# A change to a kernel

A Trainium2 kernel in raw Bass. Each change is traced through the code before it is run; then its result is given, and at the end why.

## The inputs

From the reference program:

~~~python
kernel_name = 'mk_decoder_preln_d2_seqx_r4_9524b0'
~~~

The reference program's inputs, by name, type and shape:

~~~text
x: float32 [2, 1024, 256]
ctx_1024: float32 [2, 64, 256]
mask_1x1xSxS2_bk0: bool [1, 1, 1024, 64]
mask_Bx1x1xS2_bf1: bool [2, 1, 1, 64]
L0_attn_Wq: float32 [256, 256]
L0_attn_Wk: float32 [256, 256]
L0_attn_Wv: float32 [256, 256]
L0_attn_Wo: float32 [256, 256]
L0_attn_quadrant_weights: float32 [4]
L0_xattn_Wq: float32 [256, 256]
L0_xattn_bq: float32 [256]
L0_xattn_Wk: float32 [256, 256]
L0_xattn_bk: float32 [256]
L0_xattn_Wv: float32 [256, 256]
L0_xattn_bv: float32 [256]
L0_xattn_Wo: float32 [256, 256]
L0_xattn_bo: float32 [256]
L0_ffn_router_weight: float32 [8, 256]
L0_ffn_ff_pre_act_weight: float32 [8, 1024, 256]
L0_ffn_gate_weight: float32 [8, 1024, 256]
L0_ffn_ff_post_act_weight: float32 [8, 256, 1024]
L1_attn_WQ: float32 [16, 16, 256]
L1_attn_WK: float32 [16, 16, 256]
L1_attn_WV: float32 [16, 16, 256]
L1_attn_WO: float32 [256, 256]
L1_attn_gamma: float32 [256]
L1_attn_beta: float32 [256]
L1_xattn_Wq: float32 [256, 256]
L1_xattn_bq: float32 [256]
L1_xattn_Wk: float32 [256, 256]
L1_xattn_bk: float32 [256]
L1_xattn_Wv: float32 [256, 256]
L1_xattn_bv: float32 [256]
L1_xattn_Wo: float32 [256, 256]
L1_xattn_bo: float32 [256]
L1_ffn_gate_w: float32 [256, 8]
L1_ffn_gate_b: float32 [8]
L1_ffn_w1: float32 [8, 256, 1024]
L1_ffn_b1: float32 [8, 1024]
L1_ffn_w2: float32 [8, 1024, 256]
L1_ffn_b2: float32 [8, 256]
~~~

## The kernel

This version passes the check below. Parts that the changes do not touch are left out, as marked.

~~~python
from contextlib import ExitStack, contextmanager
import numpy as np
import concourse.bass as bass
from concourse import mybir
F32 = mybir.dt.float32
BF16 = mybir.dt.bfloat16
I32 = mybir.dt.int32
U32 = mybir.dt.uint32
U8 = mybir.dt.uint8
ALU = mybir.AluOpType
ACT = mybir.ActivationFunctionType
AX = mybir.AxisListType
P = 128
B, S, D, H, DH = 2, 1024, 256, 16, 16
# ... lines 15 to 17 left out
NX = 40
TB = S // P
# ... lines 20 to 23 left out
CAP = 640
# ... lines 25 to 27 left out
    def __init__(self, sem, per=1):
        self.sem, self.per, self.base = sem, per, LAG * per
    def upto(self, step, n=None):
        return self.base + self.per * step + (self.per if n is None else n)
class Chain:
    def __init__(self, eng, sem):
        self.eng, self.sem, self.n, self.loop = eng, sem, 0, None
# ... lines 35 to 46 left out
def decoder(nc, x_in, ctxT, mask0, mask1, w, out):
    ctx = ExitStack()
    with ctx:
# ... lines 50 to 60 left out
        ps = ctx.enter_context(nc.psum_tensor("ps", [P, 8, 512], F32))
# ... lines 62 to 83 left out
        mask_u8 = sb("mask_u8", [P, TB, SC], U8)
# ... lines 85 to 93 left out
        first = sb("first", [P, E])
# ... lines 95 to 115 left out
        zrow = sb("zrow", [P, D])
        before_e = sb("before_e", [P, E, E])
        tile_no = sb("tile_no", [P, NX])
# ... lines 119 to 122 left out
        ex = sb("ex", [P, NX, E])
        exf = sb("exf", [P, NX])
        exi = sb("exi", [P, NX], I32)
        chain_dve = sem("chain_dve")
# ... lines 127 to 145 left out
        V_all = sbA("V_all", [P, B, H, TB, 32])
        QS = sbA("QS", [P, 4, S], BF16)
        KS = sbA("KS", [P, 4, S], BF16)
        VS = sbA("VS", [P, 4, TB, 32])
        Osb = sbA("Osb", [P, 512])
        mx = sbA("mx", [P, 2, TB])
        mneg = sbA("mneg", [P, 2, TB])
        mpart = sbA("mpart", [P, 2, 3, TB], BF16)
        mrow = sbA("mrow", [24, 2, P], BF16)
# ... lines 155 to 172 left out
        h_mt = sig("h_mt")
        h_mc = sig("h_mc")
        h_st = sig("h_st", 16)
        h_e = sig("h_e", 16)
        h_pv = sig("h_pv", 16)
        h_ev = sig("h_ev")
        h_fin = sig("h_fin")
        h_no = sig("h_no")
# ... lines 181 to 190 left out
        mask_no = sbX("mask_no", [P, TB, SC], U8)
# ... lines 192 to 203 left out
        x_ld = sem("x_ld")
# ... lines 205 to 232 left out
        xs0 = dram("xs0", [E * CAP, D])
        ys0 = dram("ys0", [E * CAP, D])
        xs1 = dram("xs1", [NX * P, D])
        ys1 = dram("ys1", [NX * P, D])
# ... lines 237 to 257 left out
        turns = behind(2, TB, DH // 2)
# ... lines 259 to 334 left out
        g_z = sem("g_z")
# ... lines 336 to 353 left out
        def load(eng, dst, src):
            eng.dma_start(dst, src).then_inc(loaded, 16)
# ... lines 356 to 371 left out
                ins = v.bn_aggr(mv[:, t, :], stats[:, t, :])
            c(ins)
            rsqrt(v, c, nv[:, :, t0:t1], mv[:, t0:t1, 1], LN_EPS)
        def norm_rows(v, out_, t):
            return v.tensor_scalar(out_, xr[:, bass.ds(t, 1), :].rearrange("p a d -> p (a d)"),
                                   mv[:, bass.ds(t, 1), 0:1].rearrange("p a b -> p (a b)"),
                                   nv[:, 0, bass.ds(t, 1)], ALU.subtract, ALU.mult)
        def ln_rows(v, u, s, xn_sig, tr_sig):
            v.wait_ge(tr_sig.sem, tr_sig.upto(u - 2))
            for j in range(2):
                ins = norm_rows(v, xn[:, s, j, :], 2 * u + j)
            ins.then_inc(xn_sig.sem, 1)
        def rsqrt(v, c, n4, var, eps):
            y, a, e, g = (n4[:, i] for i in range(4))
            c(v.tensor_scalar(e, var, float(eps), None, ALU.add))
            c(v.tensor_scalar(a.bitcast(I32), e.bitcast(I32), 1, None, ALU.logical_shift_right))
            c(v.tensor_scalar(y.bitcast(I32), a.bitcast(I32), -1.0, float(0x5F3759DF), ALU.mult, ALU.add))
            for _ in range(3):
                c(v.tensor_tensor(a, y, y, ALU.mult))
                c(v.scalar_tensor_tensor(out=g, in0=a, scalar=-0.5, in1=e, op0=ALU.mult, op1=ALU.mult))
                c(v.scalar_tensor_tensor(out=y, in0=g, scalar=1.5, in1=y, op0=ALU.add, op1=ALU.mult))
        POOL_LINKS = 11
        def newton(v, c, n4):
            y, a, e, g = (n4[:, i] for i in range(4))
            for i in range(3):
                c(v.tensor_tensor(a, y, y, ALU.mult))
                c(v.tensor_tensor(g, a, e, ALU.mult))
                c(v.tensor_tensor(a, g, three_halves[:], ALU.add))
                if i < 2:
                    c(v.tensor_tensor(y, y, a, ALU.mult))
        def transpose_rows(pe, u, s, bank, xn_sig, xt_sig, tr_sig):
            pe.wait_ge(xn_sig.sem, xn_sig.upto(u))
            pe.wait_ge(xt_sig.sem, xt_sig.upto(u - 2))
            for k in range(KC):
                for j in range(2):
                    ins = pe.transpose(ps[:, bank, (2 * k + j) * P:(2 * k + j + 1) * P],
                                       xn[:, s, j, k * P:(k + 1) * P], ident[:])
            ins.then_inc(tr_sig.sem, 1)
# ... lines 410 to 418 stand in the diff
            ld(bk[:], xname(layer, "bk"))
            ld(bv[:], xname(layer, "bv").partition_broadcast(P))
            ld(bo[:], xname(layer, "bo").partition_broadcast(P))
            ld(rw[:], chunked(w["L0_ffn_router_weight"] if layer == 0 else w["L1_ffn_gate_w"]))
            ld(rb[:], w["L1_ffn_gate_b"].partition_broadcast(P))
            if layer == 0:
                cv = ctxT.rearrange("(k p) (b s) -> p k b s", p=P, b=B)
                ld(ctxs[:], ctxT.rearrange("(k p) s -> p k s", p=P))
                for b in range(B):
                    for e in range(2):
                        ld(ctx2[:, b, :, e, :], cv[:, :, b, :])
                ld(woA[:], chunked(w["L0_attn_Wo"]))
                ld(hmask[:], w["c_hmask"])
                ld(halves[:], w["c_halves"])
                ld(mask_u8[:], mask0.rearrange("a b (t p) s -> p (a b t) s", p=P))
            else:
                sp.dma_start(mask1_u8[:], mask1.rearrange("b x y s -> (b x y s)").partition_broadcast(P))\
                  .then_inc(x_m1, 16)
        def sp_cross(sp, layer):
            if layer == 0:
                def rows_in(u, s):
                    sp.wait_ge(x_t[0].sem, x_t[0].upto(u - 2))
                    sp.dma_start((orow, orow2)[s][:], O_all[:, bass.ds(2 * u, 2), :]).then_inc(x_or[s].sem, 16)
                def mask_in(u, s):
                    sp.wait_ge(x_sm.sem, x_sm.upto(u - 2))
                    sp.dma_start(mslot[:, s, :, :], mask_no[:, bass.ds((2 * u) % TB, 2), :])\
                      .then_inc(x_ms[s].sem, 16)
                for step, enable in ((rows_in, None), (mask_in, x_mk)):
                    if enable is not None:
                        sp.wait_ge(enable, 1)
                    with sp.Fori(0, NP // 2) as i:
                        for s in range(2):
                            step(2 * i + s, s)
            with sp.Fori(0, NP // 2) as i:
                for s in range(2):
                    u = 2 * i + s
                    U = u + layer * NP
                    sp.wait_ge(x_lnB.sem, x_lnB.upto(U))
# ... lines 457 to 459 left out
        def steps(layer, body, eng, chain=None, links=0):
# ... lines 461 to 475 left out
        def act_cross(act, c, layer):
# ... lines 477 to 500 left out
            def body(u, U, s, mid, first, end):
                if first:
# ... lines 503 to 507 left out
                if first:
# ... lines 509 to 523 left out
        def dve_cross(v, c, layer):
            v.wait_ge(x_ld, X_LOADS[layer])
# ... lines 526 to 536 left out
            for b in range(B):
                for m in range(KC):
                    c(v.tensor_tensor(Kbd[:, b, m, :, :],
                                      kc[:, m, b * SC:b * SC + SC].unsqueeze(1).to_broadcast([P, HG, SC]),
                                      hmask[:].unsqueeze(2).to_broadcast([P, HG, SC]), ALU.mult))
            v.wait_ge(x_ctx.sem, x_ctx.upto(layer, 2))
            for b in range(B):
                c(v.tensor_tensor(vd[:, b, :], ps[:, 4, b * 256:b * 256 + 256], bv[:], ALU.add))
                for e in range(2):
# ... lines 546 to 548 left out
                    c(v.tensor_copy(Vbd[:, b, :, e, DH:DH + 1],
                                    halves[:, e:e + 1].unsqueeze(1).to_broadcast([P, HG, 1])))
# ... lines 551 to 567 left out
            def keep_logits(u, U, s):
                v.wait_ge(x_r.sem, x_r.upto(U))
                y = ps[:, (2, 7)[s], 0:2 * E].rearrange("p (j e) -> p j e", j=2)
                b = rb[:].unsqueeze(1) if layer else zeros[:, 0:1].unsqueeze(2)
                v.tensor_tensor(lg[:, bass.ds(2 * u, 2), :], y, b.to_broadcast([P, 2, E]), ALU.add)\
                 .then_inc(x_lg.sem, 1)
            S2 = ps[:, 3:5, :].rearrange("p m (h k) -> p (m h) k", h=HG)
            def softmax(u, U, j, s):
                v.wait_ge(x_s.sem, x_s.upto(U, j + 1))
                if layer == 0:
                    v.wait_ge(x_ms[s].sem, x_ms[s].upto(half_of(u)))
                    v.memset(idle[:, 0:1], 0.0)
                    c(v.copy_predicated(out=S2, mask=mslot[:, s, j:j + 1, :].to_broadcast([P, H, SC]),
                                        data=fill0[:].unsqueeze(2).to_broadcast([P, H, SC])))
                else:
                    c(v.tensor_tensor(S2, S2, mask1_f[:, bass.ds(u // 4, 1), :].to_broadcast([P, H, SC]),
# ... lines 584 to 586 left out
                v.tensor_tensor(pr[:, j, :, :], S2, mxx[:, j, :].unsqueeze(2).to_broadcast([P, H, SC]),
                                ALU.subtract).then_inc(x_sm.sem, 1)
            def outputs(U, j):
                v.wait_ge(x_av.sem, x_av.upto(U, j + 1))
                y = ps[:, 7, 0:H * (DH + 1)].rearrange("p (h d) -> p h d", h=H)
                c(v.reciprocal(recx[:].unsqueeze(2), y[:, :, DH:DH + 1]))
                v.wait_ge(x_t[2].sem, x_t[2].upto(U - 1))
                v.tensor_tensor(orow2[:, j, :].rearrange("p (h d) -> p h d", h=H), y[:, :, 0:DH],
                                recx[:].unsqueeze(2).to_broadcast([P, H, DH]), ALU.mult)\
                 .then_inc(x_no.sem, 1)
            def residual(u, U):
                v.wait_ge(x_oB.sem, x_oB.upto(U))
                x2 = xr[:, bass.ds(2 * u, 2), :]
                c(v.tensor_tensor(x2, x2, bo[:].unsqueeze(1).to_broadcast([P, 2, D]), ALU.add))
# ... lines 601 to 605 left out
            def body(u, U, s, mid, first, end):
                if first:
# ... lines 608 to 635 left out
        def pe_cross(pe, layer):
            pe.wait_ge(x_ld, X_LOADS[layer])
# ... lines 638 to 698 left out
            def scores(u, U, j, s):
                if j == 0:
                    pe.wait_ge(x_qe.sem, x_qe.upto(U))
                pe.wait_ge(x_sm.sem, x_sm.upto(U, j))
                for m in range(KC):
                    b = u // 4
                    ins = pe.matmul(ps[:, 3 + m, :], qT[:, s, m, j * P:j * P + P],
                                    Kbd[:, bass.ds(b, 1), m, :, :].rearrange("p b h k -> p (b h k)"),
                                    start=True, stop=True)
                ins.then_inc(x_s.sem, 1)
# ... lines 709 to 715 left out
            def weigh(u, U, j):
                pe.wait_ge(x_pe.sem, x_pe.upto(U, j + 1))
                pe.wait_ge(x_no.sem, x_no.upto(U, j))
                n = 2 * (DH + 1)
                for g in range(HG):
                    ins = pe.matmul(ps[:, 7, g * n:g * n + n], prT[:, g, :],
                                    Vbd[:, bass.ds(u // 4, 1), g, :, :].rearrange("p b e d -> p (b e d)"),
                                    start=True, stop=True)
                ins.then_inc(x_av.sem, 1)
            def body(u, U, s, mid, first, end):
                if mid:
                    scores(u, U, 0, s)
                if end:
                    weigh(u - 1, U - 1, 1)
                if first:
# ... lines 731 to 734 left out
                if mid:
                    scores(u, U, 1, s)
                    turn_probs(U, 0)
                if end:
                    pe.wait_ge(x_no.sem, x_no.upto(U - 1))
                    if first:
# ... lines 741 to 744 left out
                if mid:
                    weigh(u, U, 0)
# ... lines 747 to 759 left out
        def dve_top2(v, c, layer):
            bc = lambda m: m.unsqueeze(2).to_broadcast([P, NT, E])
# ... lines 762 to 768 left out
            for k in range(2):
                c(v.tensor_reduce(top[k][:], pb[:], AX.X, ALU.max))
                c(v.tensor_tensor(tm[:], pb[:], bc(top[k][:]), ALU.is_equal))
                c(v.tensor_tensor(tm[:], tm[:], desc[:].unsqueeze(1).to_broadcast([P, NT, E]), ALU.mult))
# ... lines 773 to 792 left out
        def dve_route0(v, c):
            bc = lambda m: m.unsqueeze(2).to_broadcast([P, NT, E])
            be = lambda m: m.unsqueeze(1).to_broadcast([P, NT, E])
# ... lines 796 to 803 left out
            with c.fori(BITS, 4) as i:
                c(v.tensor_tensor(cand[:].unsqueeze(1), thr[:].unsqueeze(1), bits[:, bass.ds(i, 1), :],
# ... lines 806 to 822 left out
            dve_sum(v, v.tensor_copy(tb[:], pb[:]))
            y = ps[:, 0, 0:NT * E].rearrange("p (t e) -> p t e", t=NT)
            c(v.tensor_tensor(tm[:], y, be(c8[:]), ALU.is_lt))
            c(v.tensor_tensor(tm[:], tm[:], pb[:], ALU.mult))
            c(v.tensor_tensor(Kp[:], Kp[:], tm[:], ALU.add))
            dve_sum(v, v.tensor_copy(tb[:], Kp[:]))
            c(v.tensor_tensor(Ct[:], y, be(first[:]), ALU.add))
            c(v.tensor_tensor(Wt[:], Wt[:], Kp[:], ALU.mult))
            c(v.tensor_reduce(tk[:, 0, :], Wt[:], AX.X, ALU.add))
            c(v.tensor_scalar(tk[:, 0, :], tk[:, 0, :], EPS, None, ALU.max))
            c(v.reciprocal(tk[:, 1, :], tk[:, 0, :]))
            c(v.tensor_tensor(Wt[:], Wt[:], bc(tk[:, 1, :]), ALU.mult))
            for k in range(2):
                over_experts(v, c, gw[k][:], Wt[:], oh[k][:])
                over_experts(v, c, tk[:, 2, :], Kp[:], oh[k][:])
                over_experts(v, c, tk[:, 3, :], Ct[:], oh[k][:])
                c(v.tensor_scalar(tk[:, 4, :], tk[:, 2, :], -nochoice, nochoice, ALU.mult, ALU.add))
                c(v.tensor_tensor(tk[:, 5, :], tk[:, 3, :], tk[:, 4, :], ALU.add))
                c(v.tensor_copy(idxS[k][:], tk[:, 5, :]))
                c(v.tensor_tensor(tk[:, 6, :], tk[:, 3, :], tk[:, 2, :], ALU.mult))
                c(v.tensor_copy(idxG[k][:], tk[:, 6, :]))
            v.memset(idle[:], 0.0).then_inc(r_idx, 1)
        def pe_count(pe, n):
            pe.wait_ge(r_rhs, n)
            pe.matmul(ps[:, 0, 0:E], onesb[:], c8b[:], start=True, stop=True).then_inc(r_sum, 1)
        def pe_before(pe, n):
            pe.wait_ge(r_rhs, n)
            w_ = NT * E
            pe.matmul(ps[:, 0, 0:w_], lower[:], flat(tb), start=True, stop=False)
            for t in range(1, NT):
                ins = pe.matmul(ps[:, 0, t * E:w_], onesb[:], flat(tb)[:, 0:w_ - t * E], start=False,
                                stop=(t == NT - 1))
            ins.then_inc(r_sum, 1)
        def pe_route0(pe):
            with pe.Fori(1, BITS + 1) as i:
                pe_count(pe, i)
            pe_count(pe, BITS + 1)
            pe_before(pe, BITS + 2)
# ... lines 861 to 867 stand in the diff
                        out=xs, out_offset=bass.IndirectOffsetOnAxis(ap=idxS[k][:, t:t + 1], axis=0),
                        in_=O_all[:, t, :], in_offset=None, bounds_check=rows - 1, oob_is_err=False,
                    ).then_inc(g_sc[layer], 16)
        def pool_gather(pool, c, layer, ys, rows, ready):
            for s_, val in ready:
                pool.wait_ge(s_, val)
            for t in range(NT):
                if t >= 4:
                    pool.wait_ge(g_use, layer * NT + t - 3)
                for k in range(2):
                    pool.indirect_dma_start(
                        out=(yg, yg1)[layer][:, t % 4, k, :], out_offset=None, in_=ys,
                        in_offset=bass.IndirectOffsetOnAxis(ap=idxG[k][:, t:t + 1], axis=0),
                        bounds_check=rows - 1, oob_is_err=False,
                    ).then_inc(g_ld[t % 4], 16)
        def dve_combine(v, c, layer):
            for t in range(NT):
                v.wait_ge(g_ld[t % 4], (layer * 4 + t // 4 + 1) * 32)
                c(v.scalar_tensor_tensor(out=xr[:, t, :], in0=(yg, yg1)[layer][:, t % 4, 0, :], scalar=gw[0][:, t:t + 1],
                                         in1=xr[:, t, :], op0=ALU.mult, op1=ALU.add))
                v.scalar_tensor_tensor(out=xr[:, t, :], in0=(yg, yg1)[layer][:, t % 4, 1, :], scalar=gw[1][:, t:t + 1],
                                       in1=xr[:, t, :], op0=ALU.mult, op1=ALU.add).then_inc(g_use, 1)
                if layer == 0:
                    v.wait_ge(g_use, t + 1)
                    v.memset(idle[:, 0:1], 0.0)
                    c(v.bn_stats(stats[:, t, :], xr[:, t, :]))
        WE = 3 * KC * F
        gate_w = lambda s: wide[:, s * WE:s * WE + KC * F].rearrange("p (k f) -> p k f", k=KC)
        pre_w = lambda s: wide[:, s * WE + KC * F:s * WE + 2 * KC * F].rearrange("p (k f) -> p k f", k=KC)
        post_w = lambda s: wide[:, s * WE + 2 * KC * F:(s + 1) * WE].rearrange("p (g d) -> p g d", d=D)
        HC = CAP // 2
        def sp_weights0(sp, e, s, which=range(3)):
            sp.wait_ge(f_y.sem, f_y.upto(e - 2))
            pieces = ((gate_w(s), w["L0_ffn_gate_weight"]), (pre_w(s), w["L0_ffn_ff_pre_act_weight"]),
                      (post_w(s), w["L0_ffn_ff_post_act_weight"]))
            for q in which:
                dst, src = pieces[q]
                sp.dma_start(dst, src[bass.ds(e, 1), :, :].rearrange("e (k p) n -> p (e k) n", p=P))\
                  .then_inc(f_w[s].sem, 16)
        def sp_experts0(sp):
            sp.wait_ge(g_sc[0], 2 * NT * 16)
            def rows_in(e, s):
                sp.wait_ge(f_t.sem, f_t.upto(e - 2))
                sp.dma_start(xe[:, s, :, :], xs0[bass.ds(e * CAP, CAP), :].rearrange("(r p) d -> p r d", p=P))\
# ... lines 912 to 925 left out
        def pe_experts0(pe):
# ... lines 927 to 954 left out
            def expert(e, s, last=False):
                hidden(e, s)
                for r in range(5):
                    output(e, s, r)
                    if r == 2 and not last:
# ... lines 960 to 994 left out
        def dve_route1(v, c):
            be = lambda m: m.unsqueeze(1).to_broadcast([P, NT, E])
# ... lines 997 to 1005 left out
            c(v.tensor_tensor(m3[:], before_e[:], n8[:].unsqueeze(1).to_broadcast([P, E, E]), ALU.mult))
# ... lines 1007 to 1016 left out
            c(v.tensor_tensor(ex[:], n8[:].unsqueeze(1).to_broadcast([P, NX, E]),
                              tile_no[:].unsqueeze(2).to_broadcast([P, NX, E]), ALU.is_le))
# ... lines 1019 to 1022 left out
        def sp_experts1(sp):
# ... lines 1024 to 1032 left out
            def rows_in(j, s):
                sp.wait_ge(m_t.sem, m_t.upto(j - 4))
                sp.dma_start(rows1[:, s, :], xs1[bass.ds(j * P, P), :]).then_inc(m_x[s].sem, 16)
# ... lines 1036 to 1045 left out
            with sp.Fori(0, NX // 4 - 1) as i:
# ... lines 1047 to 1050 left out
            for s in range(4):
                if s < 1:
                    hidden_weights(NX - 1, 1)
                rows_out(NX - 4 + s, s % 2)
        def steps1(body, eng):
            body(-2, 2, False, False, True)
            body(-1, 3, False, True, True)
            with eng.Fori(0, NX // 4 - 1) as i:
                for s in range(4):
                    body(4 * i + s, s, True, True, True)
            for s in range(4):
                body(NX - 4 + s, s, True, s < 3, s < 2)
# ... lines 1063 to 1107 left out
        def dve_experts1(v, c):
            def body(j, s):
                e = expert_of(v, j)
                for q in range(2):
# ... lines 1112 to 1115 left out
                    c(v.tensor_tensor(h3, ps[:, 1 + 2 * s + q, :].rearrange("p (g t) -> p g t", g=4),
                                      b.unsqueeze(2).to_broadcast([P, 4, P]), ALU.add))
# ... lines 1118 to 1124 left out
            with c.fori(NX // 2, 4) as i:
                for s in range(2):
                    body(2 * i + s, s)
        def sp_retention(sp):
            for dst, src in ((wqk[:, :, 0:D], chunked(w["L1_attn_WQ"])), (wqk[:, :, D:2 * D], chunked(w["L1_attn_WK"])),
# ... lines 1130 to 1133 left out
                sp.dma_start(dst, src).then_inc(e_ld, 16)
# ... lines 1135 to 1149 left out
        def pe_retention(pe):
            def body(t, s, mid, first, end, res, pre):
                def scores(g):
                    m = g // 2
                    src = (e_ex, e_ex1)[m]
                    pe.wait_ge(src.sem, src.upto(t))
                    pe.wait_ge(e_m.sem, e_m.upto(t, g - 1))
                    pe.matmul(ps[:, 3 + g % 2, :], qkT[:, KC + m, :],
                              qbd[:, m, 4 * (g % 2):4 * (g % 2) + 4, :].rearrange("p h q -> p (h q)"),
                              start=True, stop=True).then_inc(e_s.sem, 1)
                def weigh(g):
                    pe.wait_ge(e_m.sem, e_m.upto(t, g + 1))
                    for h in range(4):
                        d = (4 * g + h) * DH
                        ins = pe.matmul(ps[:, 5, d:d + DH], wS[:, g % 2, h, :], vR[:, s, d:d + DH],
                                        start=False, stop=(g == 3 and h == 3))
                    ins.then_inc(e_av.sem, 1)
                if mid:
                    scores(0)
                    scores(1)
                if first:
# ... lines 1171 to 1177 left out
                if mid:
# ... lines 1179 to 1182 left out
                    weigh(0)
                    scores(2)
                    weigh(1)
                    scores(3)
                if first:
# ... lines 1188 to 1197 left out
                if mid:
                    weigh(2)
                    weigh(3)
# ... lines 1201 to 1218 left out
        def act_retention(act):
            def body(t, s, mid, first, end, res, pre):
                if first:
# ... lines 1222 to 1239 left out
        def dve_retention(v, c):
            def body(t, s, mid, first, end, res, pre):
                def causal_scores(g):
                    v.wait_ge(e_s.sem, e_s.upto(t, g + 1))
                    v.wait_ge(e_av.sem, e_av.upto(t, g - 1))
                    v.tensor_tensor(wS[:, g % 2, :, :], ps[:, 3 + g % 2, :].rearrange("p (h q) -> p h q", h=4),
                                    causal[:].unsqueeze(1).to_broadcast([P, 4, P]), ALU.mult).then_inc(e_m.sem, 1)
# ... lines 1247 to 1249 left out
                if first:
                    v.wait_ge(e_qk.sem, e_qk.upto(t + 1))
                    v.tensor_tensor(vR[:, 1 - s, :].rearrange("p (h d) -> p h d", h=H),
                                    ps[:, 2, 0:D].rearrange("p (h d) -> p h d", h=H),
                                    decay[:, 1, :].unsqueeze(2).to_broadcast([P, H, DH]), ALU.mult)
                    b4 = lambda a: a.rearrange("p (g r e) -> p g r e", r=DH // 2, e=2)
                    tb_ = (t + 1) % TB
                    cs = [turns[:, q, bass.ds(tb_, 1), :] for q in range(2)]
                    raw, rot, hf = b4(ps[:, 1, :]), b4(qkr[:, 1 - s, :]), b4(half_turn[:])
                    v.tensor_tensor(rot, raw, cs[0].unsqueeze(3).to_broadcast([P, 2 * H, DH // 2, 2]), ALU.mult)
                    sn = cs[1].to_broadcast([P, 2 * H, DH // 2])
# ... lines 1261 to 1266 left out
                if res:
                    v.wait_ge(e_gr.sem, e_gr.upto(t - 2))
                    v.tensor_tensor(Rq[:].rearrange("p (h d) -> p h d", h=H),
                                    Rr[:, s, :].rearrange("p (h d) -> p h d", h=H),
                                    gnv[:, 0, :].unsqueeze(2).to_broadcast([P, H, DH]), ALU.mult)\
# ... lines 1272 to 1278 left out
                if mid:
                    v.wait_ge(e_av.sem, e_av.upto(t))
                    v.tensor_tensor(Rr[:, s, :].rearrange("p (h d) -> p h d", h=H),
                                    ps[:, 5, 0:D].rearrange("p (h d) -> p h d", h=H),
                                    decay[:, 0, :].unsqueeze(2).to_broadcast([P, H, DH]), ALU.mult)\
# ... lines 1284 to 1301 left out
                if end:
                    R3 = Rr[:, 1 - s, :].rearrange("p (h d) -> p h d", h=H)
                    Q3 = Rq[:].rearrange("p (h d) -> p h d", h=H)
                    gb = lambda a: a.unsqueeze(2).to_broadcast([P, H, DH])
# ... lines 1306 to 1316 left out
                    c(v.tensor_scalar(gnv[:, 0, :].bitcast(I32), gnv[:, 1, :].bitcast(I32), -1.0,
                                      float(0x5F3759DF), ALU.mult, ALU.add))
                    v.tensor_scalar(gnv[:, 2, :], gvar[:], -0.5, None, ALU.mult).then_inc(e_gv.sem, 1)
            v.wait_ge(e_ld, E_LOADS)
            v.memset(State[:], 0.0).then_inc(e_z, 1)
            v.wait_ge(e_z, 1)
            norm_factors(v, c)
            steps_r(body, v, c, E_LINKS)
        @block.sync
        def _(sp):
            xv = x_in.rearrange("b (t p) d -> p (b t) d", p=P)
            sp.dma_start(xr[:, 0:4, :], xv[:, 0:4, :]).then_inc(x_part[0], 16)
            for dst, src in ((ident[:], w["c_ident"]), (qwB[:], w["L0_attn_quadrant_weights"].partition_broadcast(P)),
                             (wkA, chunked(w["L0_attn_Wk"])), (wqA, chunked(w["L0_attn_Wq"])),
                             (wvA, chunked(w["L0_attn_Wv"])), (sel[:], w["c_sel"])):
                sp.dma_start(dst, src).then_inc(w_part, 16)
            for q in range(1, 4):
                sp.dma_start(xr[:, 4 * q:4 * q + 4, :], xv[:, 4 * q:4 * q + 4, :]).then_inc(x_part[q], 16)
            load(sp, desc[:], w["c_desc"])
            load(sp, first[:], w["c_first"])
            load(sp, bits[:], w["c_bits"])
            load(sp, lowf[:], w["c_lower"])
            load(sp, before_e[:], w["c_before"])
            load(sp, tile_no[:], w["c_tiles"])
            def fetch(n, sl):
                b, m, r = n // H, (n % H) // HG, (n % HG) * DH
                if n % H == 0:
                    for done in (a_p1, a_p2, a_p3, a_vs):
                        sp.wait_ge(done.sem, done.upto(4 * b + 3))
                for part, count, row in ((0, 3, 0), (1, 2, 48), (2, 1, 80)):
                    for k in range(count):
                        to = slice(row + k * DH, row + k * DH + DH)
                        sp.dma_start(QS[to, sl, :], P_all[r:r + DH, b, part, m, :]).then_inc(h_ld[sl].sem, 16)
                        sp.dma_start(KS[to, sl, :], P_all[r:r + DH, b, k, 2 + m, :]).then_inc(h_ld[sl].sem, 16)
                sp.dma_start(VS[:, sl, :, :], V_all[:, b, n % H, :, :]).then_inc(h_ld[sl].sem, 16)
            def rows(n, sl):
                sp.wait_ge(h_mc.sem, h_mc.upto(n))
                sp.dma_start(QS[96:99, sl, :], mrow[:, sl % 2, :]).then_inc(h_mr[sl].sem, 16)
# ... lines 1355 to 1365 stand in the diff
                    fetch(n + 3, (hh + 3) % 4)
                if not last or hh < 3:
# ... lines 1368 to 1373 stand in the diff
                    for sl in range(4):
                        sp.wait_ge(h_ld[sl].sem, h_ld[sl].upto(B * H // 4 - 1))
                sp_weights0(sp, hh // 2, hh // 2, (range(0, 2), range(2, 3))[hh % 2])
            sp_retention(sp)
            meet(sp, 1)
            sp_cross(sp, 0)
            meet(sp, 2)
            sp_experts0(sp)
            meet(sp, 3)
            sp_cross_weights(sp, 1)
            meet(sp, 4)
            sp_cross(sp, 1)
            meet(sp, 5)
            sp_experts1(sp)
            meet(sp, 6)
            finish(sp)
        @block.gpsimd
        def _(pool):
            c = Chain(pool, chain_pool)
            c(pool.memset(zeros[:], 0.0))
            c(pool.memset(onesb[:], 1.0))
            pool.memset(KS[96:99, :, :].rearrange("p n s -> p (n s)").bitcast(F32), TWO_ONES).then_inc(ones_set, 1)
            pool.wait_ge(ones_set, 1)
            pool.memset(zrow[:], 0.0).then_inc(z_set, 1)
            for s in sigs:
                pool.sem_inc(s.sem, LAG * s.per)
            meet(pool, 1)
            meet(pool, 2)
            pool_scatter(pool, c, 0, xs0, E * CAP)
            pool_gather(pool, c, 0, ys0, E * CAP, [(f_ys.sem, f_ys.upto(E - 1))])
            meet(pool, 3)
            pool.wait_ge(e_ld, E_LOADS)
            c(pool.memset(three_halves[:], 1.5))
            def expand(t):
                pool.wait_ge(e_ex.sem, e_ex.upto(t, 1))
                pool.tensor_tensor(qbd[:, 1, :, :], qkT[:, 1:2, :].to_broadcast([P, HG, P]),
                                   hmask[:].unsqueeze(2).to_broadcast([P, HG, P]), ALU.mult).then_inc(e_ex1.sem, 1)
                pool.wait_ge(e_ex1.sem, e_ex1.upto(t))
# ... lines 1412 to 1426 left out
            pool_scatter(pool, c, 1, xs1, NX * P)
            pool_gather(pool, c, 1, ys1, NX * P, [(s.sem, s.upto(NX // 2 - 1)) for s in m_st])
            meet(pool, 6)
        @block.scalar
        def _(act):
# ... lines 1432 to 1457 left out
            def exps(n, q0, q1):
                for q in range(q0, q1):
                    act.wait_ge(h_st.sem, h_st.upto(n, q + 1))
                    act.wait_ge(h_pv.sem, h_pv.upto(n, q - 7))
                    act.activation(PT[:, q % 8, :], ps[:, 4 + q % 2, :], ACT.Exp).then_inc(h_e.sem, 1)
            def evac(n):
                act.wait_ge(h_pv.sem, h_pv.upto(n))
                act.wait_ge(h_fin.sem, h_fin.upto(n - 1))
                act.copy(Osb[:], ps[:, 6, :]).then_inc(h_ev.sem, 1)
            def head(n, first=False):
                exps(n, 0, 2)
                if not first:
# ... lines 1470 to 1474 left out
            with act.Fori(1, B * H // 4) as i:
                for hh in range(4):
                    head(4 * i + hh)
# ... lines 1478 to 1494 left out
        def _(v):
# ... lines 1496 to 1526 left out
                v.tensor_tensor(rest[:, s, :, :],
                                ps[:, 2 + 2 * s:4 + 2 * s, :].rearrange("p m (n q) -> p (m n) q", n=2),
                                qk_of(u, 0), ALU.subtract).then_inc(a_r.sem, 1)
            def qk_last(u, s):
                v.wait_ge(a_p2.sem, a_p2.upto(u))
                v.tensor_tensor(qk_of(u, 2), rest[:, s, :, :], qk_of(u, 1), ALU.subtract).then_inc(a_p3.sem, 1)
            for u in range(2):
                ln_rows(v, u, u, a_xn, a_tr)
            c(v.tensor_copy(identb[:], ident[:]))
            factors_of(1, 2)
            for u in range(2, NP):
                if u == 4:
                    factors_of(2, 4)
                ln_rows(v, u, u % 2, a_xn, a_tr)
                if u > 2:
                    qk_last(u - 3, (u - 3) % 2)
                qk_rest(u - 2, u % 2)
            qk_last(NP - 3, 1)
            qk_rest(NP - 2, 0)
            qk_last(NP - 2, 0)
            qk_rest(NP - 1, 1)
            qk_last(NP - 1, 1)
            v.wait_ge(loaded, A_LOADS)
            c(v.tensor_copy(lower[:], lowf[:]))
            def maxima(n, s, t0, t1):
                for t in range(t0, t1):
                    v.wait_ge(h_s.sem, h_s.upto(n, t + 1))
                    v.tensor_reduce(mx[:, s, t:t + 1], ps[:, 2 * (t % 2):2 * (t % 2) + 2, :], AX.XY,
                                    ALU.max).then_inc(h_rm.sem, 1)
            def split_max(n, s):
                v.wait_ge(h_rm.sem, h_rm.upto(n))
                c(v.tensor_scalar(mneg[:, 0, :], mx[:, s, :], -1.0, None, ALU.mult))
                v.wait_ge(h_mt.sem, h_mt.upto(n - 2))
                c(v.tensor_copy(mpart[:, s, 0, :], mneg[:, 0, :]))
                c(v.tensor_tensor(mneg[:, 1, :], mneg[:, 0, :], mpart[:, s, 0, :], ALU.subtract))
                c(v.tensor_copy(mpart[:, s, 1, :], mneg[:, 1, :]))
                v.tensor_tensor(mpart[:, s, 2, :], mneg[:, 1, :], mpart[:, s, 1, :], ALU.subtract)\
                 .then_inc(h_mp.sem, 1)
# ... lines 1565 to 1571 stand in the diff
                c(v.reciprocal(rec[:].unsqueeze(3), y[:, :, :, DH:DH + 1]))
                o = O_all[:, bass.ds((n // H) * TB, TB), bass.ds((n % H) * DH, DH)]\
                    .rearrange("p (c j) d -> p j c d", c=2)
# ... lines 1575 to 1591 stand in the diff
            copy_max(0, 0, 0, 0)
            maxima(1, 1, 6, 8)
            for n in range(4):
                head(n, n, 0, n == 0)
            with c.fori(B * H // 4 - 2, 4 * 5) as i:
                for hh in range(4):
                    head(4 * i + 4 + hh, hh, i + 1)
            for hh in range(4):
                head(B * H - 4 + hh, hh, B * H // 4 - 1, False, True)
            normalise(B * H - 1)
            meet(v, 1)
            dve_cross(v, c, 0)
            meet(v, 2)
            dve_route0(v, c)
            dve_experts0(v, c)
            dve_combine(v, c, 0)
            meet(v, 3)
            dve_retention(v, c)
            meet(v, 4)
            dve_cross(v, c, 1)
            meet(v, 5)
            dve_route1(v, c)
            dve_experts1(v, c)
            dve_combine(v, c, 1)
            meet(v, 6)
        @block.tensor
        def _(pe):
            def project(u, s):
                pe.wait_ge(a_xt.sem, a_xt.upto(u))
                pe.wait_ge(a_r.sem, a_r.upto(u - 2))
                for m in range(4):
                    wm = (wqA, wkE)[m // 2]
                    for k in range(KC):
                        ins = pe.matmul(ps[:, 2 + 2 * s + m // 2, (m % 2) * 256:(m % 2) * 256 + 256],
                                        wm[:, k, (m % 2) * P:(m % 2) * P + P], xT[:, s, k, :],
                                        start=(k == 0), stop=(k == KC - 1))
                ins.then_inc(a_qk.sem, 1)
                pe.wait_ge(a_vs.sem, a_vs.upto(u - 2))
                for j in range(2):
                    for k in range(KC):
                        ins = pe.matmul(ps[:, 6 + s, j * 256:j * 256 + 256], xT[:, s, k, j * P:j * P + P],
                                        wvA[:, k, :], start=(k == 0), stop=(k == KC - 1))
                ins.then_inc(a_v.sem, 1)
            pe.wait_ge(w_part, W_LOADS)
            transpose_rows(pe, 0, 0, 0, a_xn, a_xt, a_tr)
            pe.wait_ge(a_w, 1)
            with pe.Fori(0, NP // 2 - 1) as i:
                for s in range(2):
                    transpose_rows(pe, 2 * i + s + 1, 1 - s, 1 - s, a_xn, a_xt, a_tr)
                    project(2 * i + s, s)
            transpose_rows(pe, NP - 1, 1, 1, a_xn, a_xt, a_tr)
            project(NP - 2, 0)
            project(NP - 1, 1)
            for s_ in (a_xt, a_r, a_vs):
                pe.wait_ge(s_.sem, s_.upto(NP - 1))
            def scores(n, sl, t):
                pe.wait_ge(h_rm.sem, h_rm.upto(n, t - 1))
                for q in range(2):
# ... lines 1650 to 1661 stand in the diff
                    pe.matmul(ps[32 * q:32 * q + 32, 6, :], VS[:, sl, t + q // 2, :], PT[:, (2 * t + q) % 8, :],
# ... lines 1663 to 1677 stand in the diff
                sl, s2 = hh, (hh + 2) % 4
                ahead = not (last and hh >= 2)
# ... lines 1680 to 1699 stand in the diff
                for t in range(TB):
                    scores(n, n, t)
                    if n == 1 and t == 4:
                        turn_max(0, 0)
            for n in range(4):
                head(n, n, 0, n == 0)
            with pe.Fori(1, B * H // 4 - 1) as i:
                for hh in range(4):
                    head(4 * i + hh, hh, i)
            for hh in range(4):
                head(B * H - 4 + hh, hh, B * H // 4 - 1, False, True)
            weigh(B * H - 1, 3, TB - 2)
            pe.wait_ge(h_ev.sem, h_ev.upto(B * H - 1))
            pe.wait_ge(h_no.sem, h_no.upto(B * H - 2))
            for j in range(4):
                ins = pe.matmul(ps[:, 7, j * 64:j * 64 + 64], Osb[:, j * P:j * P + P], sel[:],
                                start=True, stop=True)
            ins.then_inc(h_fin.sem, 1)
            meet(pe, 1)
            pe_cross(pe, 0)
            meet(pe, 2)
            pe_route0(pe)
            pe_experts0(pe)
            meet(pe, 3)
            pe_retention(pe)
            meet(pe, 4)
            pe_cross(pe, 1)
            meet(pe, 5)
            pe_count(pe, BITS + 4)
            pe_before(pe, BITS + 5)
            pe_experts1(pe)
            meet(pe, 6)
_NAMES = ["x", "ctx_1024", "mask_1x1xSxS2_bk0", "mask_Bx1x1xS2_bf1"]
def kernel(**inputs):
    import concourse.bacc as _bacc
    from concourse.bass_utils import run_bass_kernel_spmd as _run
    nc = _bacc.Bacc("TRN2", target_bir_lowering=False, num_devices=1)
# ... lines 1737 to 1747 left out
    give("c_tiles", np.tile(np.arange(NX, dtype=np.float32), (P, 1)))
# ... lines 1749 to 1759 left out
    give("c_keep", np.tile((np.arange(NT) % TB != TB - 1).astype(np.float32), (P, 1)))
    rate = (10.0 ** (-4.0 * np.arange(0, DH, 2, dtype=np.float32) / DH)).astype(np.float32)
    turn = (np.arange(S, dtype=np.float32)[:, None] * rate[None, :]).astype(np.float64)
    give("c_turns", np.stack([np.cos(turn), np.sin(turn)]).reshape(2, TB, P, DH // 2)
         .transpose(2, 0, 1, 3).astype(np.float32))
    for name, a in inputs.items():
# ... lines 1766 to 1768 left out
        elif name.startswith("L0_xattn_W"):
            a = a.T
        elif name in ("L1_attn_WQ", "L1_attn_WK", "L1_attn_WV"):
            a = a.reshape(D, D).T
        elif name in ("L0_ffn_ff_pre_act_weight", "L0_ffn_gate_weight", "L0_ffn_ff_post_act_weight"):
            a = a.transpose(0, 2, 1)
        elif name in ("L1_attn_gamma", "L1_attn_beta", "L0_xattn_bq", "L0_xattn_bk", "L1_xattn_bq", "L1_xattn_bk"):
            a = a.reshape(KC, P).T
        elif name == "L1_ffn_b1":
            a = a.reshape(E, F // P, P).transpose(2, 0, 1)
        elif name == "L0_ffn_router_weight":
# ... lines 1780 to 1785 left out
~~~

## The check

Each version is built for the chip and then run in the instruction-level simulator with its race detector on. The run must end, and the outputs must be finite and agree with the reference within bounds. A version can fail by a data race, a semaphore race, a deadlock, NaN or inf, wrong values, a read of memory that it has not written, or a refusal by the build. The simulator fills memory that was never written with NaN and refuses most reads of bytes that still belong to an earlier tile.

## Change 1, to the kernel above

~~~diff
--- before.py
+++ after.py
@@ -410,9 +410,12 @@
         def xname(layer, what):
             return w[f"L{layer}_xattn_{what}"]
         X_LOADS = [16 * 19, 16 * 19 + 16 * 10]
-        def sp_cross_weights(sp, layer):
+        def sp_cross_weights(sp, layer, share=0, shares=1):
+            at = [0]
             def ld(dst, src):
-                sp.dma_start(dst, src).then_inc(x_ld, 16)
+                if at[0] % shares == share:
+                    sp.dma_start(dst, src).then_inc(x_ld, 16)
+                at[0] += 1
             for n in "qkvo":
                 ld(xw[n][:], chunked(xname(layer, "W" + n)))
             ld(bq[:], xname(layer, "bq"))
@@ -861,7 +864,7 @@
             pe_before(pe, BITS + 3)
         def pool_scatter(pool, c, layer, xs, rows):
             pool.wait_ge(r_idx, layer + 1)
-            pool.wait_ge(g_z, 32)
+            pool.wait_ge(g_z, 10 * 16)
             for t in range(NT):
                 for k in range(2):
                     pool.indirect_dma_start(
@@ -1355,11 +1358,7 @@
             for n in range(3):
                 fetch(n, n)
             sp.wait_ge(z_set, 1)
-            for xs in (xs0, xs1):
-                sp.dma_start(xs.rearrange("(r p) d -> p r d", p=P),
-                             zrow[:].unsqueeze(1).to_broadcast([P, NX, D])).then_inc(g_z, 16)
             rows(0, 0)
-            sp_cross_weights(sp, 0)
             def head(n, hh, last=False):
                 if not last or hh < 1:
                     sp.wait_ge(h_pv.sem, h_pv.upto(n - 1))
@@ -1368,6 +1367,13 @@
                     rows(n + 1, (hh + 1) % 4)
             for n in range(B * H - 4):
                 head(n, n % 4)
+                if 4 <= n < 12:
+                    sp_cross_weights(sp, 0, n - 4, 8)
+                elif 14 <= n < 24 and n % 2 == 0:
+                    q = (n - 14) // 2
+                    for xs in (xs0, xs1):
+                        sp.dma_start(xs[q * 1024:q * 1024 + 1024, :].rearrange("(r p) d -> p r d", p=P),
+                                     zrow[:].unsqueeze(1).to_broadcast([P, 8, D])).then_inc(g_z, 16)
             for hh in range(4):
                 head(B * H - 4 + hh, hh, True)
                 if hh == 2:
@@ -1565,7 +1571,7 @@
             def copy_max(n, s, sl, step):
                 v.wait_ge(h_mt.sem, h_mt.upto(n))
                 v.wait_ge(h_mr[sl].sem, h_mr[sl].upto(step - 1) if sl >= 2 else h_mr[sl].upto(step - 1))
-                v.tensor_copy(mrow[:, s, :], ps[0:24, 7, 0:P // 2].bitcast(BF16)).then_inc(h_mc.sem, 1)
+                v.tensor_copy(mrow[:, s, :], ps[0:24, 7, 256:256 + P // 2].bitcast(BF16)).then_inc(h_mc.sem, 1)
             def normalise(n):
                 v.wait_ge(h_fin.sem, h_fin.upto(n))
                 y = ps[:, 7, 0:256].rearrange("p (j c d) -> p j c d", j=4, c=2)
@@ -1575,17 +1581,18 @@
                 v.tensor_tensor(o, y[:, :, :, 0:DH], rec[:].unsqueeze(3).to_broadcast([P, 4, 2, DH]),
                                 ALU.mult).then_inc(h_no.sem, 1)
             def head(n, hh, i, first=False, last=False):
-                split_max(n + 1, (hh + 1) % 2) if not (last and hh == 3) else None
                 if not (last and hh >= 2):
-                    maxima(n + 2, hh % 2, 0, 3)
+                    maxima(n + 2, hh % 2, 0, 1)
+                if not (last and hh == 3):
+                    split_max(n + 1, (hh + 1) % 2)
+                if not (last and hh >= 2):
+                    maxima(n + 2, hh % 2, 1, 4)
                 if not first:
                     normalise(n - 1)
-                if not (last and hh >= 2):
-                    maxima(n + 2, hh % 2, 3, 6)
                 if not (last and hh == 3):
                     copy_max(n + 1, (hh + 1) % 2, (hh + 1) % 4, i + (hh + 1) // 4)
                 if not (last and hh >= 2):
-                    maxima(n + 2, hh % 2, 6, 8)
+                    maxima(n + 2, hh % 2, 4, 8)
             maxima(0, 0, 0, 8)
             split_max(0, 0)
             maxima(1, 1, 0, 6)
@@ -1650,12 +1657,11 @@
                     ins = pe.matmul(ps[:, 2 * (t % 2) + q, :], QS[0:96, sl, t * P:t * P + P],
                                     KS[0:96, sl, q * 512:q * 512 + 512], start=True, stop=True)
                 ins.then_inc(h_s.sem, 1)
-            def scores_t(n, sl, t):
-                for q in range(2):
-                    pe.wait_ge(h_e.sem, h_e.upto(n, 2 * t + q - 1))
-                    pe.matmul(ps[:, 4 + q, :], KS[0:99, sl, t * P:t * P + P],
-                              QS[0:99, sl, q * 512:q * 512 + 512], start=True, stop=True)\
-                      .then_inc(h_st.sem, 1)
+            def scores_t(n, sl, t, q):
+                pe.wait_ge(h_e.sem, h_e.upto(n, 2 * t + q - 1))
+                pe.matmul(ps[:, 4 + q, :], KS[0:99, sl, t * P:t * P + P],
+                          QS[0:99, sl, q * 512:q * 512 + 512], start=True, stop=True)\
+                  .then_inc(h_st.sem, 1)
             def weigh(n, sl, t):
                 pe.wait_ge(h_e.sem, h_e.upto(n, 2 * t + 4))
                 for q in range(4):
@@ -1663,15 +1669,15 @@
                               start=(t == 0), stop=(t == TB - 2)).then_inc(h_pv.sem, 1)
             def sum_tiles(n):
                 pe.wait_ge(h_ev.sem, h_ev.upto(n))
-                pe.wait_ge(h_mc.sem, h_mc.upto(n + 1))
+                pe.wait_ge(h_no.sem, h_no.upto(n - 1))
                 for j in range(4):
                     ins = pe.matmul(ps[:, 7, j * 64:j * 64 + 64], Osb[:, j * P:j * P + P], sel[:],
                                     start=True, stop=True)
                 ins.then_inc(h_fin.sem, 1)
             def turn_max(n, s):
                 pe.wait_ge(h_mp.sem, h_mp.upto(n))
-                pe.wait_ge(h_no.sem, h_no.upto(n - 2))
-                pe.transpose(ps[0:24, 7, 0:P // 2].bitcast(BF16),
+                pe.wait_ge(h_mc.sem, h_mc.upto(n - 1))
+                pe.transpose(ps[0:24, 7, 256:256 + P // 2].bitcast(BF16),
                              mpart[:, s, :, :].rearrange("p a t -> p (a t)"), identb[:])\
                   .then_inc(h_mt.sem, 1)
             def head(n, hh, i, first=False, last=False):
@@ -1680,20 +1686,40 @@
                 pe.wait_ge(h_mr[sl].sem, h_mr[sl].upto(i))
                 if ahead:
                     pe.wait_ge(h_ld[s2].sem, h_ld[s2].upto(i + (hh + 2) // 4))
-                for t in range(TB):
-                    scores_t(n, sl, t)
-                    if t % 2 == 0 and t > 0:
-                        if t == 2:
-                            pe.wait_ge(h_ev.sem, h_ev.upto(n - 1))
-                        weigh(n, sl, t - 2)
-                    elif t == 0 and not first:
-                        weigh(n - 1, (sl + 3) % 4, TB - 2)
+                def ahead_scores(t):
                     if ahead:
-                        scores(n + 2, s2, t)
-                    if t == 3 and not first:
-                        sum_tiles(n - 1)
-                    if t == 5 and not (last and hh == 3):
-                        turn_max(n + 1, (hh + 1) % 2)
+                        for tt in (t, t + 1):
+                            scores(n + 2, s2, tt)
+                scores_t(n, sl, 0, 0)
+                scores_t(n, sl, 0, 1)
+                if not first:
+                    weigh(n - 1, (sl + 3) % 4, 6)
+                scores_t(n, sl, 1, 0)
+                scores_t(n, sl, 1, 1)
+                ahead_scores(0)
+                scores_t(n, sl, 2, 0)
+                if not first:
+                    sum_tiles(n - 1)
+                scores_t(n, sl, 2, 1)
+                scores_t(n, sl, 3, 0)
+                pe.wait_ge(h_ev.sem, h_ev.upto(n - 1))
+                weigh(n, sl, 0)
+                scores_t(n, sl, 3, 1)
+                ahead_scores(2)
+                scores_t(n, sl, 4, 0)
+                scores_t(n, sl, 4, 1)
+                weigh(n, sl, 2)
+                scores_t(n, sl, 5, 0)
+                scores_t(n, sl, 5, 1)
+                if not (last and hh == 3):
+                    turn_max(n + 1, (hh + 1) % 2)
+                ahead_scores(4)
+                scores_t(n, sl, 6, 0)
+                scores_t(n, sl, 6, 1)
+                weigh(n, sl, 4)
+                scores_t(n, sl, 7, 0)
+                scores_t(n, sl, 7, 1)
+                ahead_scores(6)
             pe.wait_ge(ones_set, 1)
             for n in range(2):
                 pe.wait_ge(h_ld[n].sem, h_ld[n].upto(0))
~~~

### Trace

1. The hunks, in order.
- `sp_cross_weights` gains `share`, `shares`; semaphore `x_ld`.
- `pool_scatter` waits `g_z` for 10 * 16 instead of 32.
- The two big zero fills of xs0/xs1 and the single weight call leave the sync prologue.
- The sync head loop issues weight shares for n = 4..11, and fills of 1024 rows for n = 14, 16, .., 22.
- `copy_max` reads `ps[0:24, 7, 256:320]` instead of columns 0:64.
- DVE `head` reorders: maxima 0, split_max, maxima 1..3, normalise, copy_max, maxima 4..7.
- `scores_t` takes q.
- `sum_tiles` swaps its `h_mc` wait for `h_no.upto(n - 1)`.
- `turn_max` swaps its `h_no` wait for `h_mc.upto(n - 1)` and writes bank 7 at 256:320.
- PE `head` is unrolled by hand.

2. Weight shares: is every load issued once? `at` starts at 0 on every call, and each call passes all the `ld` sites in the same order. Layer 0 has 4 matrices, bq, bk, bv, bo, rw, rb = 10, then ctxs, four ctx2, woA, hmask, halves, mask_u8 = 9. The 19 indices modulo 8 are covered by shares 0..7. `x_ld` reaches 16 * 19, equal to `X_LOADS[0]`. For layer 1, `at[0] % 1 == 0` issues all ten. Early readers of these buffers stand in omitted lines; `dve_cross` and `pe_cross` both wait `X_LOADS[layer]`.

3. Zero fills: q = 0..4, rows q*1024 to q*1024+1023, reach 5120. E * CAP with CAP 640 and NX * P = 40 * 128 both give 5120 (the old fill used NX tiles for both tensors). Ten DMAs of 16 give 160, the new wait. Source and destination shapes are both [128, 8, 256]. `z_set` is still waited before the loop. Only the full count is awaited, so out-of-order DMA completion does no harm.

4. PE against ACT: can the unrolled order deadlock? scores_t index k = 2t+q waits h_e(n, k-1). `weigh(n, sl, 0)` needs 4 exps, and indices 0..6 have been issued. Exp 8 needs h_pv(n, 1), given by weigh 0. scores_t(4,1) needs 8 exps, the last being q = 7, which needs only h_pv(n, 0). weigh 2 needs 8 exps. scores_t(5,1) needs 10 exps, whose q = 9 needs h_pv 2, from weigh 0. scores_t(6,1) needs 12, whose q = 11 needs h_pv 4, also weigh 0; exp 12 needs h_pv 5, from weigh 2. weigh 4 needs 12. The four weighs per head still total 16 increments. scores_t(2,0) needs exp 3, possibly behind evac(n-1), which needs weigh(n-1, 6); that is already issued. No cycle here.

5. PE against DVE progress. scores(n+2, t) waits h_rm(n+2, t-1). Scores 0 and 1 need nothing later than the end of maxima(n+1). DVE maxima 1..3 need scores 1..3, issued by `ahead_scores(2)`. `turn_max(n+1)` needs split_max(n+1), which stands after maxima 0. scores 5 needs 4 maxima, all before normalise. copy_max(n+1) needs turn_max, issued before `ahead_scores(4)`; scores 6 needs maxima 4, after copy_max. For the first head, `h_no.upto(-1)` and `h_mc.upto(-1)` are met by LAG. For the last, turn_max is skipped at hh 3 as copy_max is. This runs through.

6. DVE reorder: does maxima(n+2, 0) damage split_max(n+1)? It writes `mx` slot n%2 while split_max reads slot (n+1)%2. The extra `h_rm` increment comes from the same in-order engine after all of n+1's, so the wait keeps its meaning. Chain links remain 4 + 1 = 5 per head, matching `4 * 5`.

7. Bank 7 bytes. sum_tiles writes columns 0:256, turn_max writes 256:320 as 128 bf16, 4-byte aligned and inside the bank. The transpose clears written-bits of quadrant 0, but every sum_tiles matmul has start and stop true, so nothing is being accumulated there. Byte overlap between the two users is gone.

8. Bank 7 by bank and quadrant, pair by pair. The Trainium skill's PSUM page states that a TensorE write and a VectorE read in the same bank and quadrant collide even at disjoint columns, and must be guarded by bank.
- sum_tiles(n-1) in PE head(n) against copy_max(n): head(n) starts with `h_mr[sl].upto(i)`, raised by `rows(n)` after `h_mc.upto(n)`. Ordered.
- sum_tiles(n-1) against normalise(n-2): ordered by the new `h_no` wait.
- turn_max(n+1) against copy_max(n): ordered by `h_mc.upto(n)`.
- turn_max(n+1) against normalise(n-1): the old wait was `h_no.upto((n+1)-2)`, exactly normalise(n-1). It is removed. What is left?

9. Follow head n = 5. PE issues sum_tiles(4), raising h_fin(4). It then issues scores(7,2) and scores(7,3), the latter needing 2 maxima of 7. After scores_t 4, weigh 2 and scores_t 5 comes turn_max(6), with waits h_mp(6) and h_mc(5). DVE order is maxima(7,0), split_max(6), raising h_mp(6), maxima(7,1..3), normalise(4), copy_max(6). h_mp(6) comes before normalise(4), and h_mc(5) dates from the previous head. The h_rm values PE has seen by then are at most two maxima of 7, also before normalise(4). Through ACT, h_e depends on h_st, h_pv and evac; evac(4) waits h_fin(3), no h_no. Omitted ACT lines cannot be ruled on. Through SP, `rows(6)` waits copy_max(6), later still.

10. So TensorE's transpose into `ps[0:24, 7, 256:320]` and VectorE's reciprocal and multiply from `ps[:, 7, 0:256]` share bank 7, quadrant 0, with no printed order. Can they meet in time? After scores(7,3), DVE has maxima 2 and 3, each a reduction over 1024 PSUM values of about 1.1 us, then two short normalise ops. PE has four scores_t and four weigh matmuls, paced by exps of about 0.6 us. Both arrive at bank 7 about two microseconds later. The overlap is plausible in some of some 30 heads, and unordered in all.

11. Weighing: DMA counts, deadlock, bytes and values all close. The one open place is the bank sharing of turn_max(n+1) and normalise(n-1). The forecast is a PSUM bank conflict reported as a race; the doubt is whether the detector judges by bank or by bytes, since the columns are disjoint.

Verdict before the run: it fails with a data race (chance of passing: 37 in 100).

### Result

The version failed with a data race.

~~~text
PsumBankConflict: PSUM bank conflict (core 0): PE WRITE(ps) and the earlier DVE READ(ps) both use PSUM bank 7, partitions 0-31, and nothing orders them: the earlier instruction is DVE instruction #159 and engine PE is only synchronized with DVE instructions through #156.
Prior Instruction I-3607 : DVE Reciprocal wait:S[h_fin]>=5 out=[dt.float32@rec_set:[[8, 128], [1, 8]]] in=[dt.float32@ps_set+3600:[[4096, 128], [32, 8]]]  update:S[chain_dve]++1
Current Instruction I-7207 :  PE Matmult wait:S[h_mc]>=6 out=[dt.bfloat16@ps_set+7680:[[8192, 24], [1, 128]]] in=[dt.bfloat16@identb_set:[[128, 128], [1, 128]], dt.bfloat16@mpart_set:[[48, 128], [1, 24]]] start_tensor_calc=True stop_tensor_calc=True is_transpose=True tile_size=(128, 32) tile_position=(0, 0)  update:S[h_mt]++1
~~~

## Trying a fix

Steps 8 to 10 found this: DVE #159 is the `rec` reciprocal of normalise(n-1), the PE transpose is turn_max(n+1), and PE is synchronized only through #156. The waits `h_fin` >= 5 and `h_mc` >= 6 fit that pair. The removed `h_no` wait must return beside `h_mc`.

~~~diff
--- before.py
+++ after.py
@@ -1678,4 +1678,5 @@
                 pe.wait_ge(h_mp.sem, h_mp.upto(n))
                 pe.wait_ge(h_mc.sem, h_mc.upto(n - 1))
+                pe.wait_ge(h_no.sem, h_no.upto(n - 2))
                 pe.transpose(ps[0:24, 7, 256:256 + P // 2].bitcast(BF16),
                              mpart[:, s, :, :].rearrange("p a t -> p (a t)"), identb[:])\
~~~

The restored wait orders the transpose after normalise(n-1). That normalise needs only sum_tiles(n-1) and scores 0 to 3 of head n+2, all issued before turn_max(n+1), so no cycle arises. The prologue's `h_no.upto(-2)` is as in the passing version. The other printed bank 7 pairs have waits. The remaining risk is a second fault hidden by this one, perhaps in the deferred loads or the new head order. Chance of passing: 86 in 100.

The patched version passed the check.

The run confirms that the restored wait ends the reported conflict and the check finds no other fault behind it; the patched version was not run on a chip. The patch cures the fault: `turn_max(n + 1)` again starts after `normalise(n - 1)`, the order of the kernel before the change. It gives up the overlap of those two. The rest of the change stays, though no run tested its hunks singly. No other printed place needs mending.

## Why change 1 failed

The rule that decides is that a TensorE write and a VectorE read in one PSUM bank and quadrant must be ordered, even at disjoint columns. It comes from the Trainium skill's PSUM page, and the check applies it too. Before the change `pe.wait_ge(h_no.sem, h_no.upto(n - 2))` in `turn_max` gave that order. On a chip, harm comes where the two meet in time: the page gives error 1004 and wrong reads.

The trace in hindsight. The forecast of a race was right. Step 8 decided it, by finding that the removed wait was "exactly normalise(n-1)", and step 9 by finding that neither `h_mp`, `h_mc` nor two maxima cover it. Both hold. One detail of step 5 is off: scores 1 is issued by `ahead_scores(0)`, and `ahead_scores(2)` issues scores 2 and 3; all of them still precede `turn_max(n + 1)`, so the step's conclusion stands. The passing run of the patched version bears out the deadlock and count arguments of steps 2 to 6.

Step 9 left ACT lines unjudged; the message's "nothing orders them" settles that. The doubt in step 11, bank or bytes, is settled too: the checker reports a conflict at disjoint columns. Step 10's "about two microseconds" is an estimate that the results do not test.

To carry over. When two users of one PSUM bank are moved to disjoint columns and a wait between them is dropped or replaced, check every access by one of TensorE, VectorE and ScalarE against every access by another of them, reads and writes alike, by bank and quadrant, and name the wait that still orders each pair.
